# A change to a kernel

A Trainium2 kernel in Tile for eight cores. Each change is traced through the code before it is run; then its result is given, and at the end why.

## The inputs

From the reference program:

~~~python
kernel_name = 'mk_adaln_d1_jaxref_r8_6d157e'
~~~

The reference program's inputs, by name, type and shape, before any split over the cores:

~~~text
L0_attn_x: bfloat16 [2, 1024, 128]
L0_attn_Wk: bfloat16 [128, 128]
L0_attn_Wq: bfloat16 [128, 128]
L0_attn_Wv: bfloat16 [128, 128]
L0_attn_Wo: bfloat16 [128, 128]
L0_attn_bo: bfloat16 [128]
L0_attn_kln_w: bfloat16 [8]
L0_attn_kln_b: bfloat16 [8]
L0_attn_qln_w: bfloat16 [8]
L0_attn_qln_b: bfloat16 [8]
L0_ffn_router_w: bfloat16 [128, 8]
L0_ffn_w1: bfloat16 [8, 128, 512]
L0_ffn_b1: bfloat16 [8, 512]
L0_ffn_w2: bfloat16 [8, 512, 128]
L0_ffn_b2: bfloat16 [8, 128]
L0_c: bfloat16 [2, 128]
L0_wmod: bfloat16 [128, 768]
~~~

## The kernel

This version passes the check below.

~~~python
import numpy as np
import ml_dtypes
import concourse.bass as bass
import concourse.tile as tile
from concourse import mybir
from concourse.kernels.custom_comms.mesh import tile_mesh_allgather_device
F32 = mybir.dt.float32
BF = mybir.dt.bfloat16
U32 = mybir.dt.uint32
ACT = mybir.ActivationFunctionType
OP = mybir.AluOpType
AX = mybir.AxisListType
ENG = mybir.EngineType
GROUPS = [list(range(8))]
P = 128
EPS = 1e-5
MAX_EXPERTS = ((0, 1, 2, 3), (1, 2))
MASKED = ((), (3, 4, 5, 6, 7))
def input_shard_spec():
    return {
        "L0_attn_x": ("core_a", None, None),
        "L0_c": ("core_a", None),
    }
def _const_table():
    p = np.arange(P)
    ident = np.eye(P)
    cen = ident - (p[:, None] // 8 == p[None, :] // 8) / 8.0
    blk8 = (p[:, None] // 8 == p[None, :] // 8) / 8.0
    strict = (p[:, None] < p[None, :]) * 1.0
    hm = (p[:, None] // 8 == np.arange(16)[None, :]) * 1.0
    io = np.broadcast_to(np.arange(8.0)[None, :], (P, 8))
    sel = np.array([[1.0 if q in s else 0.0 for s in MAX_EXPERTS] for q in p])
    return np.concatenate([ident, cen, blk8, strict, hm, io, sel], 1).astype(ml_dtypes.bfloat16)
def _core_table():
    out = np.zeros((8, P, P + 24 + 32))
    k = np.arange(P)
    m = np.arange(32)
    for pid in range(8):
        b, j = pid // 4, pid % 4
        out[pid, :, :P] = np.tile(np.where(k[None, :] <= 4 * m[:, None] + j, 0.0, -1.0e30), (4, 1))
        out[pid, :, P + 24 :] = np.where(k[:, None] <= 4 * m[None, :] + j, 3.0e38, 0.0)
        for r in range(8):
            rb, rj = r // 4, r % 4
            out[pid, :, P + r] = rb == b
            out[pid, :, P + 8 + r] = rb == b and rj <= j
            out[pid, :, P + 16 + r] = rb < b
    return out.astype(ml_dtypes.bfloat16)
def kernel(tc: tile.TileContext, ins: dict, outs: list) -> None:
    nc = tc.nc
    x = ins["L0_attn_x"]
    out = outs[0]
    pid = nc.partition_id()
    j = pid % 4
    ctab = nc.inline_tensor(_const_table(), name="ctab")
    ptab = nc.inline_tensor(_core_table(), name="ptab")
    with (
        tc.tile_pool(name="cst", bufs=1) as cst,
        tc.tile_pool(name="wk", bufs=2) as wk,
        tc.tile_pool(name="pp", bufs=4) as pp,
        tc.tile_pool(name="sc", bufs=2, space=bass.MemoryType.PSUM) as scp,
        tc.tile_pool(name="nd", bufs=1, space=bass.MemoryType.PSUM) as ndp,
        tc.tile_pool(name="mm", bufs=3, space=bass.MemoryType.PSUM) as mmp,
    ):
        xa = cst.tile([P, 8, P], BF, name="xa")
        x3 = x[0].rearrange("(k p) d -> p k d", p=P)
        cT = cst.tile([P, 1], BF, name="cT")
        ct = cst.tile([P, 4 * P + 26], BF, name="ct")
        wmod = cst.tile([P, 6 * P], BF, name="wmod")
        wkq = cst.tile([P, 2, P], BF, name="wkq")
        wv = cst.tile([P, P], BF, name="wv")
        nc.sync.dma_start(xa[:, 0:2, :], x3[:, 0:2, :])
        nc.scalar.dma_start(xa[:, 2:4, :], x3[:, 2:4, :])
        nc.scalar.dma_start(cT[:], ins["L0_c"][:, :].rearrange("a d -> d a"))
        nc.sync.dma_start(ct[:], ctab[:, :])
        nc.sync.dma_start(wmod[:, 0 : 2 * P], ins["L0_wmod"][:, 0 : 2 * P])
        nc.sync.dma_start(wkq[:, 0, :], ins["L0_attn_Wk"][:, :])
        nc.sync.dma_start(wkq[:, 1, :], ins["L0_attn_Wq"][:, :])
        nc.sync.dma_start(xa[:, 4:8, :], x3[:, 4:8, :])
        nc.sync.dma_start(wv[:], ins["L0_attn_Wv"][:, :])
        nc.sync.dma_start(wmod[:, 2 * P : 6 * P], ins["L0_wmod"][:, 2 * P : 6 * P])
        ident = ct[:, 0:P]
        cen = ct[:, P : 2 * P]
        blk8 = ct[:, 2 * P : 3 * P]
        strict = ct[:, 3 * P : 4 * P]
        hmask = ct[:, 4 * P : 4 * P + 16]
        eidx = ct[:, 4 * P + 16 : 4 * P + 24]
        esel = ct[:, 4 * P + 24 : 4 * P + 26]
        lnw = cst.tile([P, 4], BF, name="lnw")
        for i, n in enumerate(["L0_attn_kln_w", "L0_attn_qln_w", "L0_attn_qln_b"]):
            src = ins[n][:]
            nc.gpsimd.dma_start(
                lnw[:, i : i + 1],
                bass.AP(tensor=src.tensor, offset=src.offset, ap=[[0, 16], [1, 8], [1, 1]]),
            )
        pt = cst.tile([P, P + 56], BF, name="pt")
        nc.sync.dma_start(pt[:], ptab[bass.ds(pid, 1), :, :].rearrange("a p f -> (a p) f"))
        cmask = pt[:, 0:P]
        cap = pt[:, P + 24 : P + 56]
        wo = cst.tile([P, P], BF, name="wo")
        nc.sync.dma_start(wo[:], ins["L0_attn_Wo"][:, :])
        bo = cst.tile([P, P], BF, name="bo")
        nc.sync.dma_start(bo[:], ins["L0_attn_bo"][:].partition_broadcast(P))
        xq = cst.tile([P, 2, P], BF, name="xq")
        nc.sync.dma_start(
            xq[:].unsqueeze(2),
            x[0].rearrange("(q p j) d -> p q j d", q=2, j=4)[:, :, bass.ds(j, 1), :],
        )
        rw = cst.tile([P, 8], BF, name="rw")
        nc.sync.dma_start(rw[:], ins["L0_ffn_router_w"][:, :])
        b1n = cst.tile([P, 512], BF, name="b1n")
        nc.gpsimd.memset(b1n[:], 0.0)
        nc.sync.dma_start(b1n[0:8, :], ins["L0_ffn_b1"][:, :])
        b2t = cst.tile([P, P], BF, name="b2t")
        nc.gpsimd.memset(b2t[:], 0.0)
        nc.sync.dma_start(b2t[0:8, :], ins["L0_ffn_b2"][:, :])
        w1 = cst.tile([P, 8, 512], BF, name="w1")
        w2 = cst.tile([P, 8, 4, P], BF, name="w2")
        for e in range(0, 8, 2):
            nc.sync.dma_start(w1[:, e : e + 2, :], ins["L0_ffn_w1"][e : e + 2].rearrange("e d f -> d e f"))
            nc.sync.dma_start(
                w2[:, e : e + 2], ins["L0_ffn_w2"][e : e + 2].rearrange("e (p t) d -> p e t d", t=4)
            )
        w1v = w1[:].rearrange("p e (f t) -> p e t f", t=4)
        order = tc.manual_schedule(engines={ENG.PE, ENG.Activation, ENG.DVE, ENG.Pool})
        order.__enter__()
        nc.scalar.preload_act_table_set("natural_log_exp_and_others")
        wz = cst.tile([P, P], BF, name="wz")
        nc.vector.memset(wz[:], 0.0)
        def warm(k):
            wp = mmp.tile([P, P], F32, tag="mm", name="wp")
            for _ in range(4 * k):
                nc.tensor.matmul(wp[:], wz[:], wz[:], start=True, stop=True)
        epsc = cst.tile([P, 1], F32, name="epsc")
        nc.vector.memset(epsc[:], EPS)
        nhalf = cst.tile([P, 1], F32, name="nhalf")
        nc.vector.memset(nhalf[:], -0.5)
        c01 = cst.tile([P, 2, 2], F32, name="c01")
        nc.vector.memset(c01[:, :, 0:1], 0.0)
        nc.vector.memset(c01[:, :, 1:2], 1.0)
        vx = cst.tile([P, 8, 16, 9], BF, name="vx")
        nc.vector.memset(vx[:, :, :, 8:9], 1.0)
        pbd = cst.tile([P, 3, 2, 8, P], BF, name="pbd")
        for i in range(3):
            nc.vector.memset(pbd[:, i, :, :, 0 : 32 * (i + 1)], 0.0)
        ones = cst.tile([P, P], BF, name="ones")
        nc.gpsimd.memset(ones[:], 1.0)
        hmx = cst.tile([P, 16, P], BF, name="hmx")
        def head_masks(hh):
            nc.gpsimd.tensor_copy(
                hmx[:, 8 * hh : 8 * hh + 8], hmask[:, 8 * hh : 8 * hh + 8].unsqueeze(2).to_broadcast([P, 8, P])
            )
        head_masks(0)
        qsc = cst.tile([P, 2], F32, name="qsc")
        kws = wk.tile([P, 1], F32, name="kws")
        nc.gpsimd.tensor_scalar(kws[:], lnw[:, 0:1], 8.0 ** -0.5, None, OP.mult)
        nc.gpsimd.tensor_tensor(qsc[:], lnw[:, 1:3], kws[:].to_broadcast([P, 2]), OP.mult)
        kone = cst.tile([P, 1], F32, name="kone")
        bnd = wk.tile([P, 2], F32, name="bnd")
        bt = cst.tile([P, 1], BF, name="bt")
        flag = cst.tile([P, 1], mybir.dt.int32, name="flag")
        nc.gpsimd.tensor_tensor(bnd[:], qsc[:], qsc[:], OP.mult)
        nc.gpsimd.tensor_scalar(bnd[:, 0:1], bnd[:, 0:1], 8.0, None, OP.mult)
        nc.gpsimd.tensor_tensor(bt[:], bnd[:, 0:1], bnd[:, 1:2], OP.add)
        shq = cst.tile([P, 2, P], F32, name="shq")
        nc.gpsimd.memset(kone[:], 0.0)
        nc.gpsimd.tensor_copy(
            shq[:].rearrange("p a b -> p (a b)"), qsc[:, 1:2].to_broadcast([P, 2 * P])
        )
        head_masks(1)
        es = cst.tile([P, 2], F32, name="es")
        idf = cst.tile([P, P], F32, name="idf")
        nc.gpsimd.tensor_copy(es[:], esel)
        nc.gpsimd.tensor_copy(idf[:], ident)
        st = wk.tile([P, 8, 6], F32, name="st")
        mv = wk.tile([P, 8, 2], F32, name="mv")
        rs = wk.tile([P, 8], F32, name="rs")
        xn = cst.tile([P, 8, P], BF, name="xn")
        hT = cst.tile([P, 8, P], BF, name="hT")
        def ln_stats(hf):
            for kt in range(4 * hf, 4 * hf + 4):
                nc.vector.bn_stats(st[:, kt, :], xa[:, kt, :])
            for kt in range(4 * hf, 4 * hf + 4):
                nc.vector.bn_aggr(mv[:, kt, :], st[:, kt, :])
        def ln_rs(hf):
            ks = slice(4 * hf, 4 * hf + 4)
            nc.scalar.activation(rs[:, ks], mv[:, ks, 1], ACT.Ln, bias=epsc[:])
            nc.scalar.activation(rs[:, ks], rs[:, ks], ACT.Exp, scale=-0.5)
        def ln_xn(eng, kt):
            eng.tensor_scalar(
                xn[:, kt, :], xa[:, kt, :], mv[:, kt, 0:1], rs[:, kt : kt + 1], OP.subtract, OP.mult
            )
        def ln_tp(kt, tp):
            nc.tensor.transpose(tp[:, kt % 4, :], xn[:, kt, :], ident)
        def ln_h(k0, k1, tp):
            nc.vector.tensor_scalar(
                hT[:, k0:k1, :], tp[:, k0 % 4 : k0 % 4 + k1 - k0, :], mc[:, 1:2], mc[:, 0:1], OP.mult, OP.add
            )
        se = wk.tile([P, 1], F32, name="se")
        sil = cst.tile([P, 1], BF, name="sil")
        mc = cst.tile([P, 4], F32, name="mc")
        def modulation(g):
            modc = mmp.tile([P, 2], F32, tag="mm", name="modc")
            for n in range(2):
                i = 3 * g + n
                nc.tensor.matmul(modc[:, n : n + 1], wmod[:, i * P : (i + 1) * P], sil[:], start=True, stop=True)
            nc.vector.tensor_tensor(mc[:, 2 * g : 2 * g + 2], modc[:], c01[:, 0, :], OP.add)
        gg = cst.tile([P, 2, P], F32, name="gg")
        wog = cst.tile([P, P], BF, name="wog")
        xqg = cst.tile([P, 2, P], F32, name="xqg")
        silb = cst.tile([P, P], BF, name="silb")
        grow = []
        def gates_mm():
            grow.append(mmp.tile([P, 2, P], F32, tag="mm", name="modr"))
            for g in range(2):
                nc.tensor.matmul(
                    grow[0][:, g, :], silb[:], wmod[:, (2 + 3 * g) * P : (3 + 3 * g) * P], start=True, stop=True
                )
        def gates():
            h = wk.tile([P, 2, P], F32, name="h")
            ab = wk.tile([P, 2, P], F32, name="ab")
            nc.vector.tensor_scalar(h[:], grow[0][:], 0.0, 0.5, OP.is_ge, OP.subtract)
            nc.vector.scalar_tensor_tensor(ab[:], h[:], 4.0, grow[0][:], OP.mult, OP.mult)
            nc.vector.scalar_tensor_tensor(gg[:], ab[:], 0.5, h[:], OP.max, OP.mult)
            nc.gpsimd.tensor_tensor(wog[:], wo[:], gg[:, 0, :], OP.mult)
            bog = wk.tile([P, P], F32, name="bog")
            nc.gpsimd.tensor_tensor(bog[:], bo[:], gg[:, 0, :], OP.mult)
            for qt in range(2):
                nc.gpsimd.tensor_tensor(xqg[:, qt, :], xq[:, qt, :], bog[:], OP.add)
        wT = cst.tile([P, 2, P], BF, name="wT")
        wc = cst.tile([P, 2, P], BF, name="wc")
        kT = cst.tile([P, 8, P], BF, name="kT")
        qp = cst.tile([P, 2, P], BF, name="qp")
        qm = cst.tile([P, 2, 16, P], BF, name="qm")
        hTj = hT[:].rearrange("p k (m j) -> p k m j", j=4)
        wq = cst.tile([P, 224], BF, name="wq")
        nc.vector.memset(wq[:], 0.0)
        def idle(k):
            for _ in range(k):
                nc.tensor.matmul(ndt[:, 288:512], wz[:], wq[:], start=False, stop=False, skip_group_check=True)
        class KProj:
            def __init__(self, k0, k1, pool, tag):
                self.k0, self.k1, self.n = k0, k1, (k1 - k0) * P
                self.pool, self.tag = pool, tag
            def mm(self):
                self.pt = self.pool.tile([P, 2, self.n], F32, tag=self.tag, name="kps")
                self.ps, self.vs = self.pt[:, 0, :], self.pt[:, 1, :]
                nc.tensor.matmul(
                    self.ps[:],
                    wc[:, 0, :],
                    hT[:, self.k0 : self.k1, :].rearrange("p a b -> p (a b)"),
                    start=True,
                    stop=True,
                )
            def sq(self):
                self.sqt = wk.tile([P, self.n], BF, tag="sq", name="sq", bufs=3)
                nc.scalar.activation(self.sqt[:], self.ps[:], ACT.Square)
            def var(self):
                nc.tensor.matmul(self.vs[:], blk8, self.sqt[:], start=True, stop=True)
            def ln(self):
                self.rk = wk.tile([P, self.n], F32, tag="rk", name="rk", bufs=3)
                nc.scalar.activation(self.rk[:], self.vs[:], ACT.Ln, bias=epsc[:])
            def exp(self):
                nc.scalar.activation(self.rk[:], self.rk[:], ACT.Exp, scale=-0.5)
            def mul(self):
                nc.vector.tensor_tensor(
                    kT[:, self.k0 : self.k1, :].rearrange("p a b -> p (a b)"), self.ps[:], self.rk[:], OP.mult
                )
            def plus(self):
                kk = kT[:, self.k0 : self.k1, :]
                nc.vector.tensor_scalar(kk, kk, kone[:], None, OP.add)
        class QProj(KProj):
            def __init__(self, qt):
                KProj.__init__(self, 0, 1, mmp, "mm")
                self.qt = qt
            def mm(self):
                self.pt = mmp.tile([P, 2, P], F32, tag="mm", name="qps")
                self.ps, self.vs = self.pt[:, 0, :], self.pt[:, 1, :]
                nc.tensor.matmul(
                    self.ps[:].rearrange("p (a b c) -> p a b c", b=32, c=1),
                    wc[:, 1, :],
                    hTj[:, 4 * self.qt : 4 * self.qt + 4, :, bass.ds(j, 1)],
                    start=True,
                    stop=True,
                )
            def mul(self):
                self.qh = wk.tile([P, P], F32, name="qh")
                nc.vector.tensor_tensor(self.qh[:], self.ps[:], self.rk[:], OP.mult)
            def aff(self):
                nc.vector.scalar_tensor_tensor(
                    qp[:, self.qt, :], self.qh[:], qsc[:, 0:1], shq[:, self.qt, :], OP.mult, OP.add
                )
        def mask_q(qt, h0, h1, eng=nc.vector):
            eng.tensor_tensor(
                qm[:, qt, h0:h1, :],
                qp[:, qt, :].unsqueeze(1).to_broadcast([P, h1 - h0, P]),
                hmx[:, h0:h1, :],
                OP.mult,
            )
        class VProj:
            def __init__(self, hf):
                self.hf = hf
            def mm(self):
                pool, tag = (scp, "sc") if self.hf == 0 else (mmp, "mm")
                self.ps = pool.tile([P, 4, P], F32, tag=tag, name="vps")
                for kt in range(4):
                    nc.tensor.matmul(self.ps[:, kt, :], hT[:, 4 * self.hf + kt, :], wv[:], start=True, stop=True)
            def ev(self, act):
                k = 4 * self.hf
                o = vx[:, k : k + 4, :, 0:8].rearrange("p k h i -> p (k h) i")
                i = self.ps[:].rearrange("p k (h i) -> p (k h) i", i=8)
                if act:
                    nc.scalar.activation(o, i, ACT.Copy)
                else:
                    nc.vector.tensor_copy(o, i)
        ndt = ndp.tile([P, 512], F32, name="nd")
        nd = ndt[:, 0 : 2 * 16 * 9].rearrange("p (q h i) -> p q h i", q=2, h=16)
        units = [(0, hh, kt) for hh in range(2) for kt in range(4)]
        units += [(1, 0, kt) for kt in (0, 1, 4, 2, 5, 3, 6, 7)]
        units += [(1, 1, kt) for kt in (0, 7, 1, 6, 2, 5, 4, 3)]
        spt = {}
        ppt = {}
        def scores(u, c):
            qt, hh, kt = units[u]
            m0 = max(0, 32 * (kt - 4 * qt))
            if u == 0:
                spt[u, c] = mmp.tile([P, 4, P], F32, tag="mm", name="s0")[:]
            elif c == 0:
                s = scp.tile([P, 8, P], F32, tag="sc", name="s")
                spt[u, 0], spt[u, 1] = s[:, 0:4], s[:, 4:8]
                spt[u] = s
            nc.tensor.matmul(
                spt[u, c][:, :, m0:P],
                kT[:, kt, :],
                qm[:, qt, 8 * hh + 4 * c : 8 * hh + 4 * c + 4, m0:P],
                start=True,
                stop=True,
                skip_group_check=True,
            )
        def expo(u):
            qt, hh, kt = units[u]
            i = kt - 4 * qt
            m0 = max(0, 32 * i)
            if i <= 0:
                pb = pp.tile([P, 8, P], BF, tag="pb", name="pb")[:]
            else:
                pb = pbd[:, i - 1, hh]
            if u == 0:
                for c in range(2):
                    nc.scalar.activation(pb[:, 4 * c : 4 * c + 4, :], spt[u, c], ACT.Exp)
            else:
                nc.scalar.activation(pb[:, :, m0:P], spt.pop(u)[:, :, m0:P], ACT.Exp)
            ppt[u] = pb
        def causal(u):
            qt, hh, kt = units[u]
            if kt >= 4 * qt:
                m0 = 32 * (kt - 4 * qt)
                pb = ppt[u][:, :, m0 : m0 + 32]
                nc.vector.tensor_tensor(pb, pb, cap.unsqueeze(1).to_broadcast([P, 8, 32]), OP.min)
        def av(u):
            qt, hh, kt = units[u]
            pb = ppt.pop(u)
            for h in range(8):
                nc.tensor.matmul(
                    nd[:, qt, 8 * hh + h, :],
                    pb[:, h, :],
                    vx[:, kt, 8 * hh + h, :],
                    start=h == 0 and (u == 0 or units[u - 1][0] < qt),
                    stop=h == 7 and (u + 1 == len(units) or units[u + 1][0] > qt),
                    skip_group_check=True,
                )
        x1 = cst.tile([P, 2, P], F32, name="x1")
        h2T = cst.tile([P, 2, P], BF, name="h2T")
        em32 = cst.tile([P, 2, 8], F32, name="em32")
        emp = cst.tile([P, 2, P], BF, name="emp")
        nc.gpsimd.memset(emp[:], 0.0)
        gk = cst.tile([P, 2], F32, name="gk")
        acc = cst.tile([P, 2, P], F32, name="acc")
        class Post:
            def __init__(self, qt):
                self.qt = qt
            def norm(self):
                rd = wk.tile([P, 16], F32, name="rd")
                nc.vector.reciprocal(rd[:], nd[:, self.qt, :, 8])
                self.o = wk.tile([P, 16, 8], BF, name="o")
                nc.vector.tensor_tensor(
                    self.o[:], nd[:, self.qt, :, 0:8], rd[:].unsqueeze(2).to_broadcast([P, 16, 8]), OP.mult
                )
            def tr(self):
                otp = mmp.tile([P, P], BF, tag="mm", name="otp")
                nc.tensor.transpose(otp[:], self.o[:].rearrange("p h i -> p (h i)"), ident)
                self.oT = wk.tile([P, P], BF, name="oT")
                nc.vector.tensor_copy(self.oT[:], otp[:])
            def wo(self):
                op = mmp.tile([P, P], F32, tag="mm", name="op")
                nc.tensor.matmul(op[:], self.oT[:], wog[:], start=True, stop=True)
                xr = x1[:, self.qt, :]
                nc.vector.tensor_tensor(xr, op[:], xqg[:, self.qt, :], OP.add)
                s2 = wk.tile([P, 6], F32, name="s2")
                self.m2 = wk.tile([P, 2], F32, name="m2")
                nc.vector.bn_stats(s2[:], xr)
                nc.vector.bn_aggr(self.m2[:], s2[:])
            def ln(self):
                self.r2 = wk.tile([P, 1], F32, name="r2")
                if self.qt == 0:
                    nc.gpsimd.tensor_scalar(self.r2[:], self.m2[:, 1:2], EPS, None, OP.add)
                    nc.gpsimd.tensor_tensor(self.r2[:], self.r2[:], nhalf[:], OP.pow)
                else:
                    nc.scalar.activation(self.r2[:], self.m2[:, 1:2], ACT.Ln, bias=epsc[:])
                    nc.scalar.activation(self.r2[:], self.r2[:], ACT.Exp, scale=-0.5)
            def hn(self):
                self.h = wk.tile([P, P], BF, name="hn")
                nc.vector.tensor_scalar(
                    self.h[:], x1[:, self.qt, :], self.m2[:, 0:1], self.r2[:], OP.subtract, OP.mult
                )
            def tr2(self):
                tp = mmp.tile([P, P], BF, tag="mm", name="tp2")
                nc.tensor.transpose(tp[:], self.h[:], ident)
                nc.vector.tensor_scalar(h2T[:, self.qt, :], tp[:], mc[:, 3:4], mc[:, 2:3], OP.mult, OP.add)
        class Route:
            def __init__(self, qt):
                self.qt = qt
            def mm(self):
                self.lg = mmp.tile([P, 8], F32, tag="mm", name="lg")
                nc.tensor.matmul(self.lg[:], h2T[:, self.qt, :], rw[:], start=True, stop=True)
            def pick(self):
                qt = self.qt
                self.mx = wk.tile([P, 8], F32, name="mx")
                nc.vector.max(self.mx[:], self.lg[:])
                ix = wk.tile([P, 8], U32, name="ix")
                nc.vector.max_index(ix[:], self.mx[:], self.lg[:])
                ixf = wk.tile([P, 1], F32, name="ixf")
                nc.vector.tensor_copy(ixf[:], ix[:, 0:1])
                nc.vector.tensor_scalar(emp[:, qt, 0:8], eidx, ixf[:], None, OP.is_equal)
                nc.gpsimd.tensor_copy(em32[:, qt, :], emp[:, qt, 0:8])
                self.nmx = wk.tile([P, 1], F32, name="nmx")
                nc.gpsimd.tensor_scalar(self.nmx[:], self.mx[:, 0:1], -1.0, None, OP.mult)
            def gate(self):
                ex = wk.tile([P, 8], F32, name="ex")
                sm = wk.tile([P, 1], F32, name="sm")
                nc.scalar.activation(ex[:], self.lg[:], ACT.Exp, bias=self.nmx[:], accum_out=sm[:])
                nc.vector.reciprocal(gk[:, self.qt : self.qt + 1], sm[:])
            def bias(self):
                etp = mmp.tile([P, P], BF, tag="mm", name="etp")
                nc.tensor.transpose(etp[:], emp[:, self.qt, :], ident)
                self.eT = wk.tile([P, P], BF, name="eT")
                nc.vector.tensor_copy(self.eT[:], etp[:])
            def bias2(self):
                yb = mmp.tile([P, P], F32, tag="mm", name="yb")
                nc.tensor.matmul(yb[:], self.eT[:], cb[:, self.qt, :], start=True, stop=True)
                nc.scalar.activation(acc[:, self.qt, :], yb[:], ACT.Copy)
        rk_in = cst.tile([P, 8, P], BF, name="rk_in")
        rk_row = cst.tile([P, 8, P], BF, name="rk_row")
        rk_all = cst.tile([P, 8, P], BF, name="rk_all")
        def rank_weights():
            def bc(k):
                return pt[:, P + 8 * k : P + 8 * k + 8].unsqueeze(2).to_broadcast([P, 8, P])
            on, ii = (t.unsqueeze(1).to_broadcast([P, 8, P]) for t in (strict, ident))
            nc.gpsimd.tensor_tensor(rk_in[:], on, bc(0), OP.mult)
            nc.gpsimd.tensor_tensor(rk_all[:], ii, bc(1), OP.mult)
            nc.gpsimd.tensor_tensor(rk_in[:], rk_in[:], rk_all[:], OP.add)
            nc.gpsimd.tensor_copy(rk_row[:], bc(0))
            nc.gpsimd.tensor_copy(rk_all[:], bc(2))
        b1t = cst.tile([P, 8, 4], BF, name="b1t")
        b1f = cst.tile([P, 8, 4], F32, name="b1f")
        nb1 = cst.tile([P, 8, 4], F32, name="nb1")
        cb = cst.tile([P, 2, P], BF, name="cb")
        bsb = cst.tile([P, P], F32, name="bsb")
        nc.gpsimd.memset(bsb[:], 0.0)
        big = cst.tile([P, 8, 512], BF, name="big")
        bigv = big[:].rearrange("p e (f t) -> p e t f", t=4)
        far = cst.tile([P, 8], F32, name="far")
        def bias_rows():
            nc.gpsimd.tensor_scalar(far[:], ident[:, 0:8], 1.0, 1.0e30, OP.subtract, OP.mult)
            for e in MASKED[1]:
                nc.gpsimd.tensor_scalar(big[:, e, :], b1n[:], idf[:, e : e + 1], far[:, e : e + 1], OP.mult, OP.add)
        def bias_in():
            btp0 = mmp.tile([P, 4, P], BF, tag="mm", name="btp0")
            for t in range(4):
                nc.tensor.transpose(btp0[:, t, :], b1n[:].rearrange("e (f t) -> e t f", t=4)[:, t, :], ident)
            nc.vector.tensor_copy(b1t[:].rearrange("p e t -> p t e"), btp0[:, :, 0:8])
            nc.gpsimd.tensor_scalar(nb1[:], b1t[:], -1.0, None, OP.mult)
            nc.gpsimd.tensor_copy(b1f[:], b1t[:])
        def bias_mid(k):
            bps = mmp.tile([P, 2], F32, tag="mm", name="bps")
            for e in (2 * k, 2 * k + 1):
                for f in range(4):
                    nc.tensor.matmul(
                        bps[:, e % 2 : e % 2 + 1], w2[:, e, f, :], b1t[:, e, f : f + 1], start=f == 0, stop=f == 3
                    )
            nc.vector.tensor_copy(bsb[:, 2 * k : 2 * k + 2], bps[:])
        def bias_out():
            btp = mmp.tile([P, P], F32, tag="mm", name="btp")
            nc.tensor.transpose(btp[:], bsb[:], idf[:])
            for qt in range(2):
                nc.vector.scalar_tensor_tensor(cb[:, qt, :], btp[:], es[:, qt : qt + 1], b2t[:], OP.mult, OP.add)
        hps, yps, hpp, pair, ysum = {}, {}, {}, [], []
        def moe_up(qt, e):
            masked = e in MASKED[qt]
            if qt == 1:
                if e % 2 == 0:
                    pair.append(scp.tile([P, 8, P], F32, tag="sc", name="hp"))
                hp = pair[-1][:, 4 * (e % 2) : 4 * (e % 2) + 4, :]
            elif e < 5:
                hp = mmp.tile([P, 4, P], F32, tag="mm", name="hp")[:]
            else:
                hp = scp.tile([P, 4, P], F32, tag="sc", name="hp")[:]
            h1 = wk.tile([P, 4, P], BF, name="h1", bufs=6)
            for f in range(4):
                nc.tensor.matmul(
                    hp[:, f, :],
                    w1v[:, e, f, :],
                    h2T[:, qt, :],
                    start=f == 0,
                    stop=not masked and f == 3,
                    skip_group_check=True,
                )
            hpp[qt, e] = hp, h1
        def moe_mask(e):
            hp = hpp[1, e][0]
            for f in range(4):
                nc.tensor.matmul(
                    hp[:, f, :], bigv[:, e, f, :], r1.eT[:], start=False, stop=f == 3, skip_group_check=True
                )
        def moe_relu(qt, e, eng, fs=range(4)):
            hp, h1 = hpp[qt, e]
            if e in MASKED[qt]:
                if eng is nc.scalar:
                    nc.scalar.activation(h1[:], hp, ACT.Relu)
                else:
                    nc.vector.tensor_scalar(h1[:], hp, 0.0, None, OP.max)
            elif e not in MAX_EXPERTS[qt]:
                for f in fs:
                    nc.scalar.activation(h1[:, f, :], hp[:, f, :], ACT.Relu, bias=b1f[:, e, f : f + 1])
            else:
                nc.vector.tensor_tensor(h1[:], hp, nb1[:, e, :].unsqueeze(2).to_broadcast([P, 4, P]), OP.max)
            hps[qt, e] = h1
        def moe_down(qt, e):
            h1 = hps.pop((qt, e))
            yp = mmp.tile([P, P], F32, tag="mm", name="yp")
            for f in range(4):
                nc.tensor.matmul(yp[:], h1[:, f, :], w2[:, e, f, :], start=f == 0, stop=f == 3)
            yps[qt, e] = yp
        def moe_sum(e):
            h1 = hps.pop((1, e))
            if not ysum:
                ysum.append(mmp.tile([P, P], F32, tag="mm", name="ysum"))
            for f in range(4):
                nc.tensor.matmul(
                    ysum[0][:], h1[:, f, :], w2[:, e, f, :], start=(e, f) == (MASKED[1][0], 0), stop=(e, f) == (MASKED[1][-1], 3)
                )
        def moe_acc(qt, e):
            nc.vector.scalar_tensor_tensor(
                acc[:, qt, :], yps.pop((qt, e))[:], em32[:, qt, e : e + 1], acc[:, qt, :], OP.mult, OP.add
            )
        def shift_scores():
            va = wk.tile([P, 4], F32, name="va")
            nc.vector.tensor_scalar(va[:], mv[:, 4:8, 1], EPS, None, OP.add)
            nc.gpsimd.tensor_tensor(rs[:, 4:8], va[:], nhalf[:].to_broadcast([P, 4]), OP.pow)
            t4 = ndt[:].rearrange("p (a b) -> p a b", b=P)
            for kt in range(4, 8):
                ln_xn(nc.vector, kt)
                nc.tensor.matmul(t4[:, kt % 4, :], xn[:, kt, :], ident, start=True, stop=True)
            ln_h(4, 8, t4)
            def normed(w, rhs, n, o):
                t = ndt[:, 0 : 2 * n].rearrange("p (a b) -> p a b", b=n)
                a = wk.tile([P, n], F32, tag="nra", name="nra")
                b = wk.tile([P, n], BF, tag="nrb", name="nrb")
                v = wk.tile([P, n], F32, tag="nrv", name="nrv")
                ps = t[:, 0, :]
                nc.tensor.matmul(
                    ps if n == 2 * P else ps.rearrange("p (a b c) -> p a b c", b=32, c=1), w, rhs, start=True, stop=True
                )
                nc.vector.tensor_copy(a[:], ps)
                nc.vector.tensor_tensor(b[:], a[:], a[:], OP.mult)
                nc.tensor.matmul(t[:, 1, :], blk8, b[:], start=True, stop=True)
                nc.vector.tensor_scalar(v[:], t[:, 1, :], EPS, None, OP.add)
                nc.gpsimd.tensor_tensor(v[:], v[:], nhalf[:].to_broadcast([P, n]), OP.pow)
                nc.vector.tensor_tensor(o, a[:], v[:], OP.mult)
            for k in range(0, 8, 2):
                kr = slice(k, k + 2)
                normed(
                    wc[:, 0, :],
                    hT[:, kr, :].rearrange("p a b -> p (a b)"),
                    2 * P,
                    kT[:, kr, :].rearrange("p a b -> p (a b)"),
                )
            mtab = wk.tile([P, 4, P], BF, name="mtab")
            nid = wk.tile([P, P], BF, name="nid")
            nc.vector.memset(mtab[:], 0.0)
            for i in range(4):
                r = slice(32 * i, 32 * i + 32)
                if i:
                    nc.vector.memset(mtab[0 : 32 * i, i, :], -1.0e30)
                nc.vector.tensor_copy(mtab[r, i, :], cmask[r, :])
            nc.vector.tensor_scalar(nid[:], ident, -0.125, None, OP.mult)
            for qt in range(2):
                qn = wk.tile([P, P], F32, name="qn")
                normed(wc[:, 1, :], hTj[:, 4 * qt : 4 * qt + 4, :, bass.ds(j, 1)], P, qn[:])
                nc.vector.tensor_scalar(qp[:, qt, :], qn[:], qsc[:, 0:1], qsc[:, 1:2], OP.mult, OP.add)
                mask_q(qt, 0, 16)
                mx = wk.tile([P, 2, 16], F32, name="mxs")
                for h in range(16):
                    for c in range(qt + 1):
                        nc.tensor.matmul(
                            t4, qm[:, qt, h, :], kT[:, 4 * c : 4 * c + 4, :], start=True, stop=c < qt
                        )
                        if c == qt:
                            nc.tensor.matmul(t4, ident, mtab[:], start=False, stop=True)
                        nc.vector.tensor_reduce(
                            mx[:, c, h : h + 1], ndt[:], AX.X, OP.max
                        )
                if qt:
                    nc.vector.tensor_tensor(mx[:, 0, :], mx[:, 0, :], mx[:, 1, :], OP.max)
                mxx = wk.tile([P, 16, 8], BF, name="mxx")
                nc.vector.tensor_copy(mxx[:], mx[:, 0, :].unsqueeze(2).to_broadcast([P, 16, 8]))
                t = ndt[:, 0:P]
                nc.tensor.matmul(t, cen, qp[:, qt, :], start=True, stop=False)
                nc.tensor.matmul(t, mxx[:].rearrange("p h i -> p (h i)"), nid[:], start=False, stop=True)
                nc.vector.tensor_tensor(qn[:], t, qp[:, qt, :], OP.subtract)
                nc.vector.tensor_tensor(shq[:, qt, :], shq[:, qt, :], qn[:], OP.add)
            nc.vector.memset(kone[:], 1.0)
        q0, q1 = QProj(0), QProj(1)
        ka, kb = KProj(0, 2, mmp, "mm"), KProj(2, 4, scp, "sc")
        kc, kd = KProj(4, 6, mmp, "mm"), KProj(6, 8, mmp, "mm")
        v0, v1 = VProj(0), VProj(1)
        warm(8)
        nc.scalar.activation(se[:], cT[:], ACT.Exp, scale=-1.0)
        ln_stats(0)
        ln_rs(0)
        nc.vector.tensor_scalar(se[:], se[:], 1.0, None, OP.add)
        nc.vector.reciprocal(se[:], se[:])
        nc.vector.tensor_tensor(sil[:], se[:], cT[:], OP.mult)
        ln_xn(nc.vector, 0)
        modulation(0)
        wtp = scp.tile([P, 2, P], BF, tag="sc", name="wtp")
        for a in range(2):
            nc.tensor.transpose(wtp[:, a, :], wkq[:, a, :], ident)
        nc.scalar.activation(wT[:], wtp[:], ACT.Copy)
        tpa = mmp.tile([P, 4, P], BF, tag="mm", name="tpa")
        tpb = mmp.tile([P, 4, P], BF, tag="mm", name="tpb")
        warm(1)
        ln_tp(0, tpa)
        ln_xn(nc.vector, 1)
        ln_tp(1, tpa)
        ln_xn(nc.vector, 2)
        wcp = scp.tile([P, 2, P], F32, tag="sc", name="wcp")
        for a in range(2):
            nc.tensor.matmul(wcp[:, a, :], wT[:, a, :], cen, start=True, stop=True)
        nc.scalar.activation(wc[:], wcp[:], ACT.Copy)
        ln_tp(2, tpb)
        ln_h(0, 2, tpa)
        ln_xn(nc.vector, 3)
        warm(1)
        ln_tp(3, tpb)
        ln_h(2, 4, tpb)
        warm(1)
        bps_ = mmp.tile([P, 1], F32, tag="mm", name="bps_")
        nc.tensor.matmul(bps_[:], blk8, bt[:], start=True, stop=True)
        nc.vector.tensor_scalar(flag[:], bps_[:], 27.0, None, OP.is_ge)
        ka.mm()
        q0.mm()
        kb.mm()
        v0.mm()
        ka.sq()
        q0.sq()
        ka.var()
        q0.var()
        for kt in range(4, 8):
            nc.vector.bn_stats(st[:, kt, :], xa[:, kt, :])
        v0.ev(False)
        for kt in range(4, 8):
            nc.vector.bn_aggr(mv[:, kt, :], st[:, kt, :])
        fv = nc.values_load(flag[0:1, 0:1], engines=[ENG.PE, ENG.DVE, ENG.Pool])
        with tc.If(fv > 0):
            shift_scores()
        warm(4)
        q0.ln()
        ka.ln()
        q0.exp()
        ka.exp()
        nc.scalar.activation(rs[:, 4:8], mv[:, 4:8, 1], ACT.Ln, bias=epsc[:])
        kb.sq()
        nc.scalar.activation(rs[:, 4:8], rs[:, 4:8], ACT.Exp, scale=-0.5)
        kb.var()
        warm(2)
        q0.mul()
        q0.aff()
        ka.mul()
        mask_q(0, 0, 4)
        ka.plus()
        mask_q(0, 4, 8)
        ln_xn(nc.vector, 4)
        ln_xn(nc.vector, 5)
        mask_q(0, 8, 16, nc.gpsimd)
        kb.ln()
        kb.exp()
        scores(0, 0)
        scores(0, 1)
        kb.mul()
        kb.plus()
        ln_xn(nc.vector, 6)
        ln_xn(nc.vector, 7)
        scores(1, 0)
        scores(1, 1)
        tp1 = mmp.tile([P, 4, P], BF, tag="mm", name="tp1")
        ln_tp(4, tp1)
        ln_tp(5, tp1)
        def tp_rest():
            ln_tp(6, tp1)
            ln_tp(7, tp1)
            ln_h(4, 8, tp1)
        p0, p1, r0, r1 = Post(0), Post(1), Route(0), Route(1)
        todo = {
            1: [tp_rest],
            2: [q1.mm, kc.mm, kd.mm],
            3: [q1.sq, kc.sq],
            4: [q1.var, kc.var, kd.sq],
            5: [q1.ln, kc.ln, q1.exp, kc.exp, q1.mul, q1.aff, lambda: mask_q(1, 0, 8), kc.mul, kc.plus, kd.var,
                lambda: mask_q(1, 8, 16, nc.gpsimd)],
            6: [kd.ln, kd.exp, kd.mul, v1.mm],
            7: [kd.plus, lambda: v1.ev(False), lambda: nc.vector.tensor_copy(silb[:], sil[:].to_broadcast([P, P]))],
            8: [gates_mm, lambda: modulation(1), gates, bias_in],
            9: [p0.norm, lambda: bias_mid(0)],
            10: [p0.tr, lambda: bias_mid(1), lambda: bias_mid(2)],
            11: [p0.wo, p0.ln, lambda: bias_mid(3)],
            12: [p0.hn],
            13: [p0.tr2, bias_out],
            14: [r0.mm, r0.pick],
            16: [r0.bias],
            17: [r0.gate],
            18: [r0.bias2, bias_rows, rank_weights],
        }
        up = lambda e: [lambda: moe_up(0, e), lambda: moe_relu(0, e, nc.vector)]
        dn = lambda e: [lambda: moe_down(0, e), lambda: moe_acc(0, e)]
        for u, fs in {
            14: up(0), 17: up(1), 18: dn(0), 19: up(2), 20: dn(1), 22: dn(2) + up(3),
        }.items():
            todo.setdefault(u, []).extend(fs)
        n = len(units)
        IDLE = [0, 0, 1, 1, 2, 2] + [0] * 16
        for u in range(n):
            if u >= 1 and u + 1 < n:
                scores(u + 1, 0)
                scores(u + 1, 1)
            expo(u)
            if u >= 1:
                causal(u - 1)
            for v in [v for v in sorted(ppt) if v < u - (units[v][2] >= 4 * units[v][0])]:
                av(v)
            for f in todo.get(u, []):
                f()
            if 2 <= u:
                idle(IDLE[u - 2])
        moe_up(0, 4)
        for v in sorted(ppt)[:-1]:
            av(v)
        causal(n - 1)
        av(n - 1)
        moe_relu(0, 4, nc.scalar)
        p1.norm()
        moe_up(0, 5)
        moe_down(0, 3)
        p1.tr()
        moe_up(0, 6)
        moe_relu(0, 5, nc.scalar)
        p1.wo()
        moe_relu(0, 6, nc.scalar, (0, 1))
        p1.ln()
        moe_relu(0, 6, nc.scalar, (2, 3))
        moe_acc(0, 3)
        moe_down(0, 4)
        moe_acc(0, 4)
        moe_up(0, 7)
        moe_relu(0, 7, nc.scalar)
        moe_down(0, 5)
        p1.hn()
        p1.tr2()
        moe_acc(0, 5)
        r1.mm()
        moe_up(1, 0)
        moe_up(1, 1)
        moe_down(0, 6)
        r1.pick()
        moe_up(1, 2)
        moe_up(1, 3)
        moe_acc(0, 6)
        r1.gate()
        moe_relu(1, 0, nc.scalar)
        eall = cst.tile([P, 8, 2, 8], BF, name="eall")
        tile_mesh_allgather_device(tc, eall[:], emp[:, :, 0:8], "R p q e -> S p R q e", replica_groups=GROUPS)
        yq = cst.tile([P, 2, P], BF, name="yq")
        yall = cst.tile([P, 2, 8, P], BF, name="yall")
        ov = out.rearrange("b (q p j) d -> q p b (j d)", q=2, j=4)
        ranks = []
        g2 = wk.tile([P, 2], F32, name="g2")
        def rank_mm():
            pps = mmp.tile([P, 2, 8], F32, tag="mm", name="pps")
            ranks.append(pps)
            mm = [(pps[:], rk_in[:, r, :], eall[:, r]) for r in range(8)]
            mm += [
                (pps[:], rk_all[:, r, :], eall[:, r, i : i + 1, :].to_broadcast([P, 2, 8]))
                for r in range(4)
                for i in range(2)
            ]
            mm += [(pps[:, 1, :], rk_row[:, r, :], eall[:, r, 0, :]) for r in range(8)]
            for i, (o, w, v) in enumerate(mm):
                nc.tensor.matmul(o, w, v, start=i == 0, stop=i == len(mm) - 1, skip_group_check=True)
        def keep(q):
            pj = wk.tile([P, 8], F32, name="pj")
            pos = wk.tile([P, 1], F32, name="pos")
            nc.vector.scalar_tensor_tensor(
                pj[:], ranks[0][:, q, :], 1.0, em32[:, q, :], OP.mult, OP.mult, accum_out=pos[:]
            )
            nc.vector.tensor_scalar(g2[:, q : q + 1], pos[:], 256.5, gk[:, q : q + 1], OP.is_le, OP.mult)
        def base1():
            yt = wk.tile([P, P], F32, name="yt")
            nc.gpsimd.tensor_scalar(yt[:], acc[:, 1, :], g2[:, 1:2], None, OP.mult)
            nc.gpsimd.tensor_tensor(yt[:], yt[:], gg[:, 1, :], OP.mult)
            nc.gpsimd.tensor_tensor(x1[:, 1, :], yt[:], x1[:, 1, :], OP.add)
        def finish(q):
            yt = wk.tile([P, P], F32, name="yt")
            if q == 0:
                nc.gpsimd.tensor_scalar(yt[:], acc[:, q, :], g2[:, q : q + 1], None, OP.mult)
                nc.gpsimd.tensor_tensor(yt[:], yt[:], gg[:, 1, :], OP.mult)
                nc.gpsimd.tensor_tensor(yq[:, q, :], yt[:], x1[:, q, :], OP.add)
            else:
                nc.vector.scalar_tensor_tensor(yt[:], ysum[0][:], g2[:, q : q + 1], gg[:, 1, :], OP.mult, OP.mult)
                nc.vector.tensor_tensor(yq[:, q, :], yt[:], x1[:, q, :], OP.add)
            tile_mesh_allgather_device(tc, yall[:, q], yq[:, q, :], "R p f -> S p R f", replica_groups=GROUPS)
            nc.sync.dma_start(ov[q], yall[:, q].rearrange("p (b j) d -> p b (j d)", b=2))
        moe_down(0, 7)
        r1.bias()
        moe_acc(0, 7)
        moe_mask(3)
        moe_relu(1, 1, nc.vector)
        moe_relu(1, 2, nc.vector)
        moe_relu(1, 3, nc.scalar)
        moe_down(1, 0)
        moe_up(1, 4)
        moe_up(1, 5)
        moe_mask(4)
        moe_mask(5)
        r1.bias2()
        moe_acc(1, 0)
        moe_relu(1, 4, nc.scalar)
        moe_relu(1, 5, nc.vector)
        moe_down(1, 1)
        moe_acc(1, 1)
        moe_down(1, 2)
        moe_acc(1, 2)
        moe_up(1, 6)
        moe_up(1, 7)
        moe_mask(6)
        moe_mask(7)
        moe_relu(1, 6, nc.scalar)
        moe_relu(1, 7, nc.vector)
        rank_mm()
        moe_sum(3)
        moe_sum(4)
        moe_sum(5)
        moe_sum(6)
        moe_sum(7)
        keep(0)
        keep(1)
        finish(0)
        base1()
        finish(1)
        order.__exit__(None, None, None)
~~~

## The check

Each version is built for the chip and then run in the instruction-level simulator with its race detector on. The run must end, and the outputs must be finite and agree with the reference within bounds. A version can fail by a data race, a semaphore race, a deadlock, NaN or inf, wrong values, a read of memory that it has not written, or a refusal by the build. The simulator fills memory that was never written with NaN and refuses most reads of bytes that still belong to an earlier tile. Tile gives a tile its slot at its first write; tiles of one tag take their slots in the order in which the code first writes them, while other ready work may be reordered; a deadlock over slots is found when the kernel is built.

## Change 1, to the kernel above

~~~diff
--- before.py
+++ after.py
@@ -56,7 +56,7 @@
     with (
         tc.tile_pool(name="cst", bufs=1) as cst,
         tc.tile_pool(name="wk", bufs=2) as wk,
-        tc.tile_pool(name="pp", bufs=4) as pp,
+        tc.tile_pool(name="pp", bufs=6) as pp,
         tc.tile_pool(name="sc", bufs=2, space=bass.MemoryType.PSUM) as scp,
         tc.tile_pool(name="nd", bufs=1, space=bass.MemoryType.PSUM) as ndp,
         tc.tile_pool(name="mm", bufs=3, space=bass.MemoryType.PSUM) as mmp,
@@ -316,7 +316,7 @@
         nd = ndt[:, 0 : 2 * 16 * 9].rearrange("p (q h i) -> p q h i", q=2, h=16)
         units = [(0, hh, kt) for hh in range(2) for kt in range(4)]
         units += [(1, 0, kt) for kt in (0, 1, 4, 2, 5, 3, 6, 7)]
-        units += [(1, 1, kt) for kt in (0, 7, 1, 6, 2, 5, 4, 3)]
+        units += [(1, 1, kt) for kt in (0, 7, 1, 6, 4, 5, 2, 3)]
         spt = {}
         ppt = {}
         def scores(u, c):
@@ -540,18 +540,21 @@
             for f in range(4):
                 nc.tensor.matmul(yp[:], h1[:, f, :], w2[:, e, f, :], start=f == 0, stop=f == 3)
             yps[qt, e] = yp
+        def sum_bias():
+            ysum.append(mmp.tile([P, P], F32, tag="mm", name="ysum"))
+            nc.tensor.matmul(ysum[0][:], r1.eT[:], cb[:, 1, :], start=True, stop=False)
         def moe_sum(e):
             h1 = hps.pop((1, e))
-            if not ysum:
-                ysum.append(mmp.tile([P, P], F32, tag="mm", name="ysum"))
             for f in range(4):
                 nc.tensor.matmul(
-                    ysum[0][:], h1[:, f, :], w2[:, e, f, :], start=(e, f) == (MASKED[1][0], 0), stop=(e, f) == (MASKED[1][-1], 3)
+                    ysum[0][:], h1[:, f, :], w2[:, e, f, :], start=False, stop=(e, f) == (MASKED[1][-1], 3)
                 )
         def moe_acc(qt, e):
-            nc.vector.scalar_tensor_tensor(
-                acc[:, qt, :], yps.pop((qt, e))[:], em32[:, qt, e : e + 1], acc[:, qt, :], OP.mult, OP.add
-            )
+            yp, a, g = yps.pop((qt, e))[:], acc[:, qt, :], em32[:, qt, e : e + 1]
+            if (qt, e) == (1, 0):
+                nc.vector.tensor_scalar(a, yp, g, None, OP.mult)
+            else:
+                nc.vector.scalar_tensor_tensor(a, yp, g, a, OP.mult, OP.add)
         def shift_scores():
             va = wk.tile([P, 4], F32, name="va")
             nc.vector.tensor_scalar(va[:], mv[:, 4:8, 1], EPS, None, OP.add)
@@ -691,6 +694,8 @@
         mask_q(0, 4, 8)
         ln_xn(nc.vector, 4)
         ln_xn(nc.vector, 5)
+        ln_xn(nc.gpsimd, 6)
+        ln_xn(nc.gpsimd, 7)
         mask_q(0, 8, 16, nc.gpsimd)
         kb.ln()
         kb.exp()
@@ -698,8 +703,6 @@
         scores(0, 1)
         kb.mul()
         kb.plus()
-        ln_xn(nc.vector, 6)
-        ln_xn(nc.vector, 7)
         scores(1, 0)
         scores(1, 1)
         tp1 = mmp.tile([P, 4, P], BF, tag="mm", name="tp1")
@@ -713,31 +716,30 @@
         todo = {
             1: [tp_rest],
             2: [q1.mm, kc.mm, kd.mm],
-            3: [q1.sq, kc.sq],
-            4: [q1.var, kc.var, kd.sq],
-            5: [q1.ln, kc.ln, q1.exp, kc.exp, q1.mul, q1.aff, lambda: mask_q(1, 0, 8), kc.mul, kc.plus, kd.var,
-                lambda: mask_q(1, 8, 16, nc.gpsimd)],
-            6: [kd.ln, kd.exp, kd.mul, v1.mm],
-            7: [kd.plus, lambda: v1.ev(False), lambda: nc.vector.tensor_copy(silb[:], sil[:].to_broadcast([P, P]))],
-            8: [gates_mm, lambda: modulation(1), gates, bias_in],
-            9: [p0.norm, lambda: bias_mid(0)],
-            10: [p0.tr, lambda: bias_mid(1), lambda: bias_mid(2)],
-            11: [p0.wo, p0.ln, lambda: bias_mid(3)],
-            12: [p0.hn],
-            13: [p0.tr2, bias_out],
-            14: [r0.mm, r0.pick],
-            16: [r0.bias],
-            17: [r0.gate],
-            18: [r0.bias2, bias_rows, rank_weights],
+            3: [q1.sq, kc.sq, q1.var, kc.var],
+            4: [q1.ln, q1.exp, kc.ln, kc.exp, kd.sq, q1.mul, q1.aff, lambda: mask_q(1, 0, 8), kc.mul, kc.plus,
+                kd.var, lambda: mask_q(1, 8, 16, nc.gpsimd)],
+            5: [kd.ln, kd.exp, kd.mul, kd.plus, v1.mm],
+            6: [lambda: v1.ev(False), lambda: nc.vector.tensor_copy(silb[:], sil[:].to_broadcast([P, P]))],
+            7: [gates_mm, lambda: modulation(1)],
+            8: [gates, bias_in],
+            10: [p0.norm, lambda: bias_mid(0), lambda: bias_mid(1)],
+            11: [p0.tr, lambda: bias_mid(2), lambda: bias_mid(3)],
+            12: [p0.wo, p0.ln],
+            13: [p0.hn, bias_out],
+            14: [p0.tr2],
+            15: [r0.mm, r0.pick],
+            17: [r0.bias],
+            18: [r0.gate],
+            19: [r0.bias2, bias_rows, rank_weights],
         }
         up = lambda e: [lambda: moe_up(0, e), lambda: moe_relu(0, e, nc.vector)]
         dn = lambda e: [lambda: moe_down(0, e), lambda: moe_acc(0, e)]
-        for u, fs in {
-            14: up(0), 17: up(1), 18: dn(0), 19: up(2), 20: dn(1), 22: dn(2) + up(3),
-        }.items():
+        for u, fs in {16: up(0), 18: up(1), 19: dn(0), 20: up(2), 21: dn(1), 22: up(3) + dn(2)}.items():
             todo.setdefault(u, []).extend(fs)
         n = len(units)
-        IDLE = [0, 0, 1, 1, 2, 2] + [0] * 16
+        IDLE = [0, 1, 1, 2, 2, 2] + [0] * 16
+        LAG = 2
         for u in range(n):
             if u >= 1 and u + 1 < n:
                 scores(u + 1, 0)
@@ -745,8 +747,11 @@
             expo(u)
             if u >= 1:
                 causal(u - 1)
-            for v in [v for v in sorted(ppt) if v < u - (units[v][2] >= 4 * units[v][0])]:
-                av(v)
+            for v in sorted(ppt):
+                if v < u - LAG * (units[v][2] >= 4 * units[v][0]):
+                    av(v)
+                elif units[v][0] == 0:
+                    break
             for f in todo.get(u, []):
                 f()
             if 2 <= u:
@@ -779,13 +784,14 @@
         r1.mm()
         moe_up(1, 0)
         moe_up(1, 1)
+        r1.pick()
         moe_down(0, 6)
-        r1.pick()
         moe_up(1, 2)
         moe_up(1, 3)
         moe_acc(0, 6)
+        moe_relu(1, 0, nc.scalar)
         r1.gate()
-        moe_relu(1, 0, nc.scalar)
+        r1.bias()
         eall = cst.tile([P, 8, 2, 8], BF, name="eall")
         tile_mesh_allgather_device(tc, eall[:], emp[:, :, 0:8], "R p q e -> S p R q e", replica_groups=GROUPS)
         yq = cst.tile([P, 2, P], BF, name="yq")
@@ -814,36 +820,29 @@
             nc.vector.tensor_scalar(g2[:, q : q + 1], pos[:], 256.5, gk[:, q : q + 1], OP.is_le, OP.mult)
         def base1():
             yt = wk.tile([P, P], F32, name="yt")
-            nc.gpsimd.tensor_scalar(yt[:], acc[:, 1, :], g2[:, 1:2], None, OP.mult)
-            nc.gpsimd.tensor_tensor(yt[:], yt[:], gg[:, 1, :], OP.mult)
-            nc.gpsimd.tensor_tensor(x1[:, 1, :], yt[:], x1[:, 1, :], OP.add)
+            nc.vector.scalar_tensor_tensor(yt[:], acc[:, 1, :], g2[:, 1:2], gg[:, 1, :], OP.mult, OP.mult)
+            nc.vector.tensor_tensor(x1[:, 1, :], yt[:], x1[:, 1, :], OP.add)
         def finish(q):
             yt = wk.tile([P, P], F32, name="yt")
-            if q == 0:
-                nc.gpsimd.tensor_scalar(yt[:], acc[:, q, :], g2[:, q : q + 1], None, OP.mult)
-                nc.gpsimd.tensor_tensor(yt[:], yt[:], gg[:, 1, :], OP.mult)
-                nc.gpsimd.tensor_tensor(yq[:, q, :], yt[:], x1[:, q, :], OP.add)
-            else:
-                nc.vector.scalar_tensor_tensor(yt[:], ysum[0][:], g2[:, q : q + 1], gg[:, 1, :], OP.mult, OP.mult)
-                nc.vector.tensor_tensor(yq[:, q, :], yt[:], x1[:, q, :], OP.add)
+            a = acc[:, 0, :] if q == 0 else ysum[0][:]
+            nc.vector.scalar_tensor_tensor(yt[:], a, g2[:, q : q + 1], gg[:, 1, :], OP.mult, OP.mult)
+            nc.vector.tensor_tensor(yq[:, q, :], yt[:], x1[:, q, :], OP.add)
             tile_mesh_allgather_device(tc, yall[:, q], yq[:, q, :], "R p f -> S p R f", replica_groups=GROUPS)
             nc.sync.dma_start(ov[q], yall[:, q].rearrange("p (b j) d -> p b (j d)", b=2))
-        moe_down(0, 7)
-        r1.bias()
-        moe_acc(0, 7)
-        moe_mask(3)
         moe_relu(1, 1, nc.vector)
         moe_relu(1, 2, nc.vector)
+        moe_down(0, 7)
+        moe_mask(3)
         moe_relu(1, 3, nc.scalar)
+        moe_acc(0, 7)
         moe_down(1, 0)
         moe_up(1, 4)
         moe_up(1, 5)
         moe_mask(4)
         moe_mask(5)
-        r1.bias2()
         moe_acc(1, 0)
         moe_relu(1, 4, nc.scalar)
-        moe_relu(1, 5, nc.vector)
+        moe_relu(1, 5, nc.scalar)
         moe_down(1, 1)
         moe_acc(1, 1)
         moe_down(1, 2)
@@ -853,9 +852,10 @@
         moe_mask(6)
         moe_mask(7)
         moe_relu(1, 6, nc.scalar)
-        moe_relu(1, 7, nc.vector)
+        moe_relu(1, 7, nc.scalar)
+        sum_bias()
+        moe_sum(3)
         rank_mm()
-        moe_sum(3)
         moe_sum(4)
         moe_sum(5)
         moe_sum(6)
~~~

### Trace

1. Hunks in order.
- `pp` goes from 4 to 6 slots, each [P,8,P] BF = 2 KiB per partition, so 4 KiB more.
- The second-head units of qt 1 become kt 0,7,1,6,4,5,2,3.
- `sum_bias` opens `ysum` with the bias matmul. `moe_sum` never starts a group. `moe_acc(1,0)` writes `acc[:,1]` instead of adding to it.
- `ln_xn` 6 and 7 move to Pool.
- `todo`, `IDLE` and `LAG` are new, as is the av selection loop.
- `r1.pick`, `r1.gate` and `r1.bias` move earlier, and `r1.bias2` goes.
- `base1` and `finish` run on DVE.
- The final order changes: several ReLUs go to ACT, and `rank_mm` follows `moe_sum(3)`.

2. Pool `ln_xn`. The operands `xa`, `mv`, `rs` and `xn` are all in SBUF, and `bias_rows` already gives Pool a `tensor_scalar` with two pointer scalars. `rs[:, 4:8]` gets its final `ACT.Exp` above the call. The reader is `ln_tp(6, tp1)` in `tp_rest` at u=1, on PE, after the write in the text, so Tile inserts the wait. ACT's `rs` work depends on nothing later on Pool, so no cycle forms.

3. av loop. Can a qt 1 unit start the bank before qt 0 ends? Unit 8 carries `start=True`, which clears the written bits of the whole `nd` bank. The Trainium skill's PSUM page says a second start makes an open group's next matmul overwrite.
- u=0 to 2: nothing is taken, because 0 < u-2 fails and the loop breaks.
- u=3: av(0). u=4: av(1). u=8: av(5). u=9: av(6), then v=7 fails 7<7 and `elif units[v][0] == 0: break` stops unit 8.
- u=10: av(7), av(8), av(9), then 10 (kt 4) is held.

Unit 7's stop and unit 8's start therefore stay in order, and `p0.norm` at u=10 follows av(7).

4. The qt 1 remainder. u=12: av(11). u=13: av(10). u=14: av(13). u=15: av(12). u=17: 14, 16. u=18: 15. u=19: 18. u=20: 17. u=22: 19. u=23: 20 and 22, with 21 failing 21<21. The tail `sorted(ppt)[:-1]` is [21], then av(23), which holds the stop. Order inside the sum does not matter, since only unit 8 starts. `causal(21)` is emitted at u=22, before av(21); unit 23 is kt 3, so its causal does nothing.

5. `pb` lifetimes. Pool tiles are taken by units with kt-4*qt <= 0: 0, 4, 8, 9, 10, 11, 13, 16, 18, 20, 22, 23. The worst overlap is 8, 9, 10 at u=10, or 20, 22, 23 at u=23: three of six. `pbd` reuse: unit 17 writes `pbd[:,2,1]`, last read by av(7) at u=10; unit 21 writes `pbd[:,0,1]`, last read by av(5) at u=8. The zeroed columns 0:m0 match, as i is the same index in both uses.

6. `idle` now first runs at u=3. av(0) is emitted before it in that iteration and its start clears the bank's bits, so columns 288:512 are overwritten with zeros rather than added to stale data. Nothing reads them.

7. `mm` slots, three banks.
- u=2: q1, kc, kd take the slots of the two `s0` tiles (freed by expo(0)) and `tp1` (freed by `ln_h`).
- u=5: `v1.mm` takes q1's slot, since `q1.mul` is at u=4. kc and kd are freed by their `mul`.
- u=7: `modr` lives until `gates` at u=8; `modc` is read at once; `btp0` at u=8 finds a slot.
- u=10, 11: each `bps` is copied out at once.
- u=15 to 18: `lg` lives until `r0.gate` at u=18; hp(0), `etp` and hp(1) rotate over the other two slots and each is drained by DVE without needing `lg`.

No tile waits on a reader behind its own PE instruction.

8. Producers for the new `todo`. `silb` at 6 precedes `gates_mm` at 7. `modulation(1)` at 7 precedes `tr2` at 14. `bias_in` at 8 precedes `bias_mid` at 10. `bias_mid(3)` at 11 precedes `bias_out` at 13, which precedes `r0.bias2` at 19. `kd.var` at 4 follows `kd.sq`. `mask_q(1, 0, 8)` at 4 precedes scores(8), issued at u=7. `v1.ev` at 6 precedes av(10) at 13. `rk` and `sq`, at three slots, hold q1, kc, kd after the earlier trio is consumed. `acc[:,0]` is written by `bias2` at 19 before `dn(0)` in the same list.

9. Tail, `sc` slots. Pair 0 takes hp(0,6)'s slot and pair 1 hp(0,7)'s, both with their ReLUs emitted earlier. Pair 2 needs `moe_relu(1,0)` and (1,1), both above `moe_up(1,4)`. Pair 3 needs (1,2) and (1,3), likewise above. `moe_mask(3)` follows `r1.bias`, now earlier, so `r1.eT` exists. Each expert has its own 2 KiB bank of the pair, so its start clears only its own group.

10. `mm` in the tail: `lg`, yp6 and `etp` coexist. `r1.gate` (ACT) needs only `pick` and Pool's `nmx`, so `lg` is freed. `h1` has six slots; at `moe_relu(1,5)` experts 1 to 5 are live, and at (1,7) experts 3 to 7. Five fit.

11. Is the bias lost without `r1.bias2`? `sum_bias` multiplies `r1.eT` by `cb[:, 1, :]` into `ysum` with start, and experts 3 to 7 add to it. `acc[:,1]` is first written by `moe_acc(1,0)` through `tensor_scalar`, with em32 set by `r1.pick`, and is read only afterwards. `base1` adds acc*g2*gg into x1 and `finish(1)` adds ysum*g2*gg, so the sum is unchanged and the bias counted once.

12. `rank_mm` takes the third bank beside `ysum` and an already drained yp. It waits for the `emp` gather; nothing that gather depends on lies behind it on PE, as `pick` is far earlier. On DVE, `finish` reads at most one PSUM tensor per instruction (`ysum`). `yt` has two slots, and its third use waits only for the first's earlier DVE and Pool-free reads.

13. Forecast: the riskiest new access is unit 8's starting av while qt 0's last diagonal unit is delayed by `LAG`; `elif units[v][0] == 0: break` closes it. The slot cycles and the moved bias also close, so a pass is expected. The body of the gather routine is not printed; its call arguments are unchanged.

Verdict before the run: it passes the check (chance of passing: 89 in 100).

### Result

The version passed the check.

## Why change 1 passed

A near version produced NaN or inf:

~~~text
concourse.bass_interp.WorkerFailure: Worker process crashed during simulation: 1 (exit code 1), 2 (exit code 1), 3 (exit code 1), 4 (exit code 1), 5 (exit code 1), 6 (exit code 1), 7 (exit code 1), 8 (exit code 1)
Worker 1 raised bass_rust.NonfiniteError: rd_873 has 6144 nonfinite elements, 37.5%
(The other workers' errors are in this exception's `raised`, and on stderr.)
~~~

From that version to this one:

~~~diff
--- before.py
+++ after.py
@@ -748,6 +748,9 @@
             if u >= 1:
                 causal(u - 1)
-            for v in [v for v in sorted(ppt) if v < u - LAG * (units[v][2] >= 4 * units[v][0])]:
-                av(v)
+            for v in sorted(ppt):
+                if v < u - LAG * (units[v][2] >= 4 * units[v][0]):
+                    av(v)
+                elif units[v][0] == 0:
+                    break
             for f in todo.get(u, []):
                 f()
~~~

The place most easily broken is the order of unit 7 and unit 8. `start=h == 0 and (u == 0 or units[u - 1][0] < qt)` makes unit 8 start a group in the `nd` bank, while unit 7, qt 0's last, still has to add.

By the PSUM skill page, a start clears the written bits of the whole bank in the written quadrants, and a later non-start matmul overwrites where the bit is clear. That rule decides the case.

In the near version with `LAG = 2`, at u=9 unit 7 fails 7 < 7, but unit 8 (kt 0, not diagonal) passes 8 < 9 and runs first. At u=10 av(7) then overwrites heads 8 to 15 of qt 0. Its `pbd` columns 0:96 are zero, so the sums in column 8 are zero for 96 of 128 queries and `nc.vector.reciprocal(rd[:], nd[:, self.qt, :, 8])` gives inf. That is 96/128 × 8/16 = 37.5%, the share in the message. The count 6144 is 8 × 768, as `rd` is read broadcast to `[P, 16, 8]`.

Here `elif units[v][0] == 0: break` stops the u=9 pass at unit 7, so at u=10 av(7) precedes av(8). The first kernel was protected by its lag of one: 7 < 8 holds at u=9, and `sorted(ppt)` puts 7 first.

On a chip. No chip run of this version is shown, and a pass in the simulator leaves that open.

The trace in hindsight. Step 3 decided it: it asked whether unit 8 could start the bank before qt 0 ends, ran u=9 and u=10, and closed on the `break` line. The near version's message confirms that this was the real risk.

Step 1 is false in one point: `r1.gate` does not move earlier, since `moe_relu(1, 0, nc.scalar)` used to follow it and now comes before it. No later step rests on that. The recounts agree: the av schedule through u=23, three of six `pp` slots at u=10 and u=23, five of six `h1` slots, and `idle` first at u=3 behind av(0).

The pass settles, for the simulator, the slot rotation in steps 7, 9 and 10 and the moved bias in step 11. Step 13 named the unprinted gather body; no verdict rested on it.

To carry over. When the lag of some accumulating units changes, list the emission order around the unit that carries `start=True` and check that every earlier group in that PSUM bank has issued its last matmul, since a start clears the whole bank's bits in the quadrants written.
